# A change to a kernel

A Trainium2 kernel in raw Bass. Each change is traced through the code before it is run; then its result is given, and at the end why.

## The kernel

This version passes the check below. Lines that stand in the diff are not repeated here, as marked.

~~~python
import concourse.bass as bass
# ... lines 2 to 17 stand in the diff
V_LAG = 1
H_LAG = 3
# ... lines 20 to 69 stand in the diff
        now = [x for x in SHARES if x[0] <= u][-1]
        shares = dict(zip(("scalar", "tensor", "pool"), now[1:]))
        shares["vector"] = 1 - sum(shares.values())
        for by in owed:
            owed[by] += shares[by] * d["cols"]
        may = [by for by in owed if shares[by] > 0]
        if "tensor" in may and (u - last_sum < SUM_GAP or d["cols"] < BANK or u + SUM_GAP + H_LAG >= len(units)):
            may.remove("tensor")
        if u + 2 >= len(units):
            may = ["vector"]
        d["by"] = max(may, key=lambda by: owed[by])
        owed[d["by"]] -= d["cols"]
        if d["by"] == "tensor":
            last_sum = u
def pairwise_tower_kernel(nc, dense_ctx, ids, tables, param, W_top1, b_top1, W_top2, b_top2, W_top3, out):
# ... lines 85 to 92 stand in the diff
    H1, H2 = W_top2.shape
# ... lines 94 to 103 stand in the diff
        return done_by("pool", u) + done_by("tensor", u)
# ... lines 105 to 147 stand in the diff
        ring = [u for u in range(NU) if units[u]["by"] in by]
# ... lines 149 to 160 stand in the diff
        def ps(name, shape):
            return ctx.enter_context(nc.psum_tensor(name, shape, F32))
        def sem(name):
# ... lines 164 to 196 stand in the diff
        reduced_v = sem("reduced_v")
        summed = sem("summed")
        reduced_h = sem("reduced_h")
        reduced_s = sem("reduced_s")
# ... lines 201 to 207 stand in the diff
        y_done = sem("y_done")
        y_ready = sem("y_ready")
        stored = sem("stored")
        WEIGHTS = 16 * 6
        def slot(u):
            by = units[u]["by"]
            if by in ("pool", "tensor"):
                ring, slots, reduced, n = prod_h, H_SLOTS, reduced_h, prepared(u) - 1
            elif by == "vector":
                ring, slots, reduced, n = prod_v, V_SLOTS, reduced_v, done_by(by, u) - 1
            else:
                ring, slots, reduced, n = prod_s, A_SLOTS, reduced_s, done_by(by, u) - 1
# ... lines 220 to 243 stand in the diff
            sp.dma_start(w2[:], W_top2.rearrange("(m p) n -> p m n", p=P)).then_inc(weights_in, 16)
# ... lines 245 to 252 stand in the diff
        @block.gpsimd
        def _(pool):
            pool.memset(ident[:], 0.0).then_inc(ident_zero, 1)
            pool.wait_ge(ident_zero, 1)
# ... lines 257 to 273 stand in the diff
                    pool.tensor_tensor(p[:, :, 0, :], p[:, :, 0, :], p[:, :, 1, :], ALU.add).then_inc(halved, 1)
# ... lines 275 to 295 stand in the diff
                    pe.wait_ge(dense_in, 16)
                pe.wait_ge(reduced_v, done_by("vector", u))
                if prepared(u):
                    pe.wait_ge(reduced_h, prepared(u))
                if done_by("scalar", u):
                    pe.wait_ge(reduced_s, done_by("scalar", u))
                take_abank()
                for c in range(PER):
# ... lines 304 to 332 stand in the diff
                                         start=(x == 0), stop=(x == M2 - 1))
                last.then_inc(abank_full, 1)
            def sum_unit(u):
                pe.wait_ge(multiplied, u + 1)
                if summed_unit[0] is not None:
                    pe.wait_ge(reduced_h, prepared(summed_unit[0]))
                summed_unit[0] = u
                v = slot(u)[0].rearrange("p (q k f) -> p k q f", k=SUMS, f=E // SUMS)
                to = vbank[:, 0:units[u]["cols"] // SUMS].rearrange("p (q f) -> p q f", f=E // SUMS)
# ... lines 342 to 394 stand in the diff
                    last = pe.matmul(upsum[2][:, n, 0:PB], w2[:, m, n * P:(n + 1) * P], h1[:, s, m, :],
                                     start=(m == 0), stop=(m == M1 - 1))
                    if m == M1 - 1:
                        last.then_inc(l2_done, 1)
            for n in range(M2):
                pe.wait_ge(h2_ready, n + 1)
                last = pe.matmul(abank[0:1, 0:PB], w3[:, n:n + 1], h2[:, s, n, :], start=(n == 0), stop=(n == M2 - 1))
            last.then_inc(y_done, 1)
        @block.vector
        def _(dve):
            def reduce(u):
                d = units[u]
                ring, n, slots, reduced = slot(u)
                blocks = d["blocks"]
                if d["by"] == "pool":
                    dve.wait_ge(halved, done_by("pool", u))
                    v = ring.rearrange("p (q h f) -> p q h f", h=2, f=E // 2)[:, :, 0, :]
                    v = v.rearrange("p (c q) f -> p c q f", c=blocks)
                elif d["by"] == "tensor":
                    dve.wait_ge(summed, done_by("tensor", u))
                    v = vbank[:, 0:d["cols"] // SUMS].rearrange("p (c q f) -> p c q f", c=blocks, f=E // SUMS)
                else:
# ... lines 417 to 464 stand in the diff
                d = units[u]
                ring = slot(u)[0]
                act.wait_ge(multiplied, u + 1)
                for r in range(d["blocks"]):
                    for q in range(d["n"]):
                        at = (r * d["n"] + q) * E
# ... lines 471 to 490 stand in the diff
            act.wait_ge(y_done, 1)
            act.activation(yT[:, s * PB:(s + 1) * PB], abank[0:1, 0:PB], ACT.Copy).then_inc(y_ready, 1)
def kernel(**inputs):
    import numpy as np
    import concourse.bacc as bacc
    from concourse.bass_utils import run_bass_kernel_spmd
    nc = bacc.Bacc("TRN2", target_bir_lowering=False, num_devices=1)
    arrays = {}
    def give(name, a):
        a = np.ascontiguousarray(a)
        arrays[name] = a
        return nc.dram_tensor(name, a.shape, mybir.dt.from_np(a.dtype), kind="ExternalInput").ap()
    named = {n: give(n, inputs[n]) for n in ("dense_ctx", "ids", "W_top2")}
    for n in ("b_top1", "b_top2", "W_top3"):
        named[n] = give(n, np.asarray(inputs[n]).reshape(-1, P).T)
    B, N = inputs["ids"].shape
# ... lines 507 to 527 stand in the diff
    return r.results[0]["out"]
~~~

## The check

Each version is built for the chip and then run in the instruction-level simulator with its race detector on. The run must end, and the outputs must be finite and agree with the reference within bounds. A version can fail by a data race, a semaphore race, a deadlock, NaN or inf, wrong values, a read of memory that it has not written, or a refusal by the build. The simulator fills memory that was never written with NaN and refuses most reads of bytes that still belong to an earlier tile. The race detector takes semaphore waits and drains, with what follows from them, as order. Queue order serves between TensorE's matmuls and transposes, except in the row-tile case below; on another engine it does not order a compute instruction's write after an earlier compute instruction's read, whatever the distance. It also counts as data races, when nothing orders them, two engines on one PSUM bank and 32-partition quadrant, reads included; two matmuls from different row tiles of one tiling mode into one bank and quadrant; and two Pool instructions in which different Q7 cores both read or both write the same 16 partitions, the cores being counted from each operand's start partition. A wait on an engine's compute instruction covers its earlier compute instructions. Most reads of SBUF or PSUM bytes last written under another tensor's name are refused, padding included.

## Change 1, to the kernel above

~~~diff
--- before.py
+++ after.py
@@ -2,16 +2,18 @@
 from concourse import mybir
 from contextlib import ExitStack
 F32 = mybir.dt.float32
+F32R = mybir.dt.float32r
 U32 = mybir.dt.uint32
 ALU = mybir.AluOpType
 ACT = mybir.ActivationFunctionType
 AX_X = mybir.AxisListType.X
 P = 128
 BANK = 512
-PASSES = 1
 U_TILES = 3
 X_SLOTS = 4
-W_SLOTS = 3
+D_SLOTS = 2
+R_SLOTS = 2
+W_SLOTS = 6
 V_SLOTS = 3
 H_SLOTS = 4
 A_SLOTS = 3
@@ -20,50 +22,49 @@
 T_LAG = 2
 SUM_GAP = 4
 SUMS = 8
-TURN_BACK = 6
-GATHER_FROM, GATHER_STEP = 44, 1.6
-SHARES = [(0, 0.24, 0.2, 0.0), (130, 0.17, 0.16, 0.55)]
+AHEAD = 2
+LOW_AFTER = 2
+TURN_FROM, TURN_BACK, TURN_GAP = 24, 8, 3
+COPY_BACK = 5
+GATHER_FIRST, GATHER_BACK = 18, 18
+LAST_FIELDS = 2
+SHARES = [(0, 0.3, 0.15, 0.0), (50, 0.29, 0.14, 0.4), (150, 0.29, 0.14, 0.5)]
 def cut_units(N, E, BB):
-    units, couples = [], []
-    per = BB // PASSES
-    for s in range(PASSES):
-        at_z = 0
-        for k in range(N // 2 - 1, -1, -1):
-            couples.append({"s": s, "k": k, "first": len(units)})
-            chunks = []
-            for half in (0, 1):
-                i = 2 * k + half
-                j, mine = i + 1, []
-                while j < N:
-                    n = min(2 * BANK // E, N - j)
-                    mine.append((half, i, j, n))
-                    j += n
-                chunks.append(mine)
-            for t in range(max(len(c) for c in chunks)):
-                now = [c[t] for c in chunks if t < len(c)]
-                at = {}
-                for half, i, j, n in now:
-                    at[half] = at_z
-                    at_z += n
-                for c in range(s * per, (s + 1) * per):
-                    for half, i, j, n in now:
-                        two = per > 1 and n * E <= BANK
-                        if two and (c - s * per) % 2:
-                            continue
-                        units.append({"s": s, "q": len(couples) - 1, "half": half, "i": i, "j": j, "n": n, "c": c,
-                                      "blocks": 2 if two else 1, "w": (j - 2 * k - 1 - half) * E, "z": at[half],
-                                      "cols": n * E * (2 if two else 1)})
-            couples[-1]["end"] = len(units)
-    return units, couples
+    units, loads = [], []
+    most = 2 * BANK // E
+    parts = [(range(N - 2, LAST_FIELDS - 1, -1), [(0, BB)]),
+             (range(LAST_FIELDS - 1, -1, -1), [(c, BB // 2) for c in range(0, BB, BB // 2)])]
+    at_w = at_z = 0
+    for fields, sets in parts:
+        chunks = []
+        for i in fields:
+            j = i + 1
+            while j < N:
+                n = min(most, N - j)
+                if not chunks or loads[-1]["width"] + n * E > most * E:
+                    loads.append({"at": at_w, "width": 0, "first": None})
+                chunks.append({"i": i, "j": j, "n": n, "load": len(loads) - 1, "w": loads[-1]["width"], "z": at_z})
+                loads[-1]["width"] += n * E
+                at_w += n * E
+                at_z += n
+                j += n
+        for first, count in sets:
+            for chunk in chunks:
+                blocks = min(count, most // chunk["n"])
+                blocks = 4 if blocks >= 4 else 2 if blocks >= 2 else 1
+                for c in range(first, first + count, blocks):
+                    load = loads[chunk["load"]]
+                    load["first"] = len(units) if load["first"] is None else load["first"]
+                    load["end"] = len(units) + 1
+                    units.append(dict(chunk, c=c, blocks=blocks, cols=blocks * chunk["n"] * E))
+    return units, loads
 def pair_order(N, E, BB):
-    units, _ = cut_units(N, E, BB)
     order = {}
-    for d in units:
-        if d["s"] == 0:
-            for q in range(d["n"]):
-                order[d["z"] + q] = (d["i"], d["j"] + q)
+    for d in cut_units(N, E, BB)[0]:
+        for q in range(d["n"]):
+            order[d["z"] + q] = (d["i"], d["j"] + q)
     return [order[at] for at in range(len(order))]
-def share_units(units, E):
+def share_units(units):
     owed = {"scalar": 0.0, "tensor": 0.0, "pool": 0.0, "vector": 0.0}
     last_sum = -SUM_GAP
     for u, d in enumerate(units):
@@ -85,8 +86,8 @@
     B, N = ids.shape
     E = tables[0].shape[1]
     BB = B // P
-    PER = BB // PASSES
-    COUPLES = N // 2
+    HALVES = 2
+    PER = BB // HALVES
     NP = N * (N - 1) // 2
     DC = dense_ctx.shape[1]
     Z = NP + DC
@@ -94,10 +95,13 @@
     G = -(-Z // P)
     M1, M2 = H1 // P, H2 // P
     PB = PER * P
-    assert 2 * E == P and B % (P * PASSES) == 0 and N % 2 == 0
-    units, couples = cut_units(N, E, BB)
-    NU, NQ = len(units), len(couples)
-    share_units(units, E)
+    FIRST = N - 2
+    assert 2 * E == P and BB == 4 and B == BANK and M1 % 2 == 0 and M2 == 2
+    units, loads = cut_units(N, E, BB)
+    NU, NL = len(units), len(loads)
+    share_units(units)
+    begins = [min(u for u in range(NU) if units[u]["i"] == i) for i in range(N - 1)]
+    ends = [max(u for u in range(NU) if units[u]["i"] == i) + 1 for i in range(N - 1)]
     def done_by(engine, u):
         return sum(1 for x in units[:u + 1] if x["by"] == engine)
     def prepared(u):
@@ -105,43 +109,57 @@
     def rows_of(g):
         return min(P, Z - g * P)
     def group_end(s, g):
-        return max(u for u in range(NU) if units[u]["s"] == s and units[u]["z"] + DC < (g + 1) * P)
-    def width(q):
-        return (N - 1 - 2 * couples[q]["k"]) * E
+        return max(u for u in range(NU) if units[u]["c"] < (s + 1) * PER and units[u]["c"] + units[u]["blocks"] > s * PER
+                   and units[u]["z"] + DC < (g + 1) * P)
+    EARLY = sum(1 for g in range(G) if group_end(0, g) < begins[LAST_FIELDS - 1])
+    LATE = list(range(EARLY, G))
     bank_at = {}
     taken_up = set()
     def place(u, what):
         while u in taken_up:
             u += 1
         taken_up.add(u)
-        bank_at[min(u, NU)] = bank_at.get(min(u, NU), []) + [what]
+        bank_at[u] = bank_at.get(u, []) + [what]
         return u + 1
-    for q in range(1, NQ):
-        back = 0 if q < COUPLES // 2 else TURN_BACK
-        place(max(couples[q]["first"] - back, couples[q - 1]["first"] + (1 if back else 0)), ("x", q, 0))
-    LATE = []
-    for s in range(PASSES):
-        at = 0
-        for g in range(G):
-            at = max(at, group_end(s, g) + 8)
-            if s + 1 == PASSES and at >= NU - 8:
-                LATE.append(g)
-            else:
-                at = place(at, ("group", s, g))
-        if s + 1 < PASSES:
-            for m in range(M1):
-                at = place(at + 3, ("layer1", s, m))
-            at += 4
-            for m in range(M2):
-                at = place(at + 4, ("layer2", s, m))
-            place(at + 6, ("layer3", s, 0))
+    for i in range(FIRST - 1, -1, -1):
+        if i > TURN_FROM:
+            bank_at.setdefault(begins[i], []).extend([("x", i, 0), ("x_low", i, 0)])
+            taken_up.add(begins[i])
         else:
-            assert LATE and LATE[0] > 0
-            for m in range(M1):
-                at = place(at, ("part", s, m))
-    bank_order = [("x", 0, 0)] + [e for u in range(NU + 1) for e in bank_at.get(u, [])]
+            at = max(begins[i] - TURN_BACK, begins[i + 1] + 1)
+            at = place(at, ("x", i, 0))
+            place(min(at - 1 + TURN_GAP, begins[i] - 1), ("x_low", i, 0))
+    steps = sorted((u, n) for u in bank_at for n in range(len(bank_at[u])))
+    for (u, n), (v, m) in zip(steps, steps[1:]):
+        if bank_at[u][n][0] == "x":
+            assert bank_at[v][m] == ("x_low", bank_at[u][n][1], 0)
+            taken_up.update(range(u, v + 1))
+    at = [0, 0]
+    for g in range(EARLY):
+        for s in range(HALVES):
+            at[s] = place(max(at[s], group_end(s, g) + 8), ("group", s, g))
+    after = max(at)
+    for s in range(HALVES):
+        for m in range(0, M1, 2):
+            after = place(after, ("part", s, m))
+    assert after < group_end(0, G - 1)
+    after = 0
+    for g in LATE:
+        after = place(max(after, group_end(0, g) + H_LAG + 2), ("group", 0, g))
+    for m in range(0, M1, 2):
+        after = place(after, ("layer1", 0, m))
+    after = place(after, ("layer2", 0, 0))
+    place(after, ("layer3", 0, 0))
+    for u in [u for u in bank_at if u > NU]:
+        bank_at.setdefault(NU, []).extend(bank_at.pop(u))
+    bank_order = [("x", FIRST, 0), ("x_low", FIRST, 0)] + [e for u in range(NU + 1) for e in bank_at.get(u, [])]
     bank_count = {e: n + 1 for n, e in enumerate(bank_order)}
     EVENTS = len(bank_order)
+    split_at = {}
+    for w in range(AHEAD, NL):
+        first = loads[w - AHEAD]["first"]
+        split_at.setdefault(("high", first), []).append(w)
+        split_at.setdefault(("low", min(first + LOW_AFTER, loads[w]["first"] - 1)), []).append(w)
     sum_at = {u + T_LAG: u for u in range(NU) if units[u]["by"] == "tensor"}
     reduce_at = {}
     for by, lag, slots in ((("vector",), V_LAG, V_SLOTS), (("pool", "tensor"), H_LAG, H_SLOTS)):
@@ -149,12 +167,17 @@
         for n, u in enumerate(ring):
             after = min(u + lag, ring[n + slots] - 1) if n + slots < len(ring) else u + lag
             reduce_at.setdefault(min(after, NU - 1), []).append(u)
-    gathers = [(q, f, c) for q in range(NQ) for f in (2 * couples[q]["k"] + 1, 2 * couples[q]["k"])
-               for c in range(couples[q]["s"] * PER, (couples[q]["s"] + 1) * PER)]
-    early = N * PER
+    load_at, copy_at = {}, {}
+    for l in range(R_SLOTS, NL):
+        free = [u for (what, u), now in split_at.items() if what == "low" and l - R_SLOTS in now]
+        load_at.setdefault(max([0] + free), []).append(l)
+    for u in range(NU):
+        for what, i, _ in bank_at.get(u, []):
+            if what == "x":
+                copy_at.setdefault(u if i > TURN_FROM else max(u - COPY_BACK, begins[min(i + 2, FIRST)]), []).append(i)
     gather_at = {}
-    for n in range(early, len(gathers)):
-        gather_at.setdefault(min(int(GATHER_FROM + (n - early) * GATHER_STEP), NU - 1), []).append(n)
+    for f in range(N - 1 - GATHER_FIRST, -1, -1):
+        gather_at.setdefault(max(begins[f] - TURN_BACK - GATHER_BACK, 0), []).append(f)
     with ExitStack() as ctx:
         def sb(name, shape, dt=F32):
             return ctx.enter_context(nc.sbuf_tensor(name, shape, dt))
@@ -164,33 +187,39 @@
             return ctx.enter_context(nc.semaphore(name))
         rows_id = sb("rows_id", [P, BB, N], ids.dtype)
         emb = sb("emb", [P, BB, N, E])
-        xT = sb("xT", [P, X_SLOTS, PB])
-        w = sb("w", [P, W_SLOTS, (N - 1) * E])
+        twice = sb("twice", [P, D_SLOTS, BB, 2, E])
+        xT = sb("xT", [P, X_SLOTS, 2, B], F32R)
+        w_raw = sb("w_raw", [P, R_SLOTS, 2 * BANK])
+        w = sb("w", [P, W_SLOTS, 2 * BANK], F32R)
         prod_v = sb("prod_v", [P, V_SLOTS, 2 * BANK])
         prod_h = sb("prod_h", [P, H_SLOTS, 2 * BANK])
         prod_s = sb("prod_s", [P, A_SLOTS, 2 * BANK])
         z = sb("z", [P, BB, Z])
-        zT = sb("zT", [P, PASSES, G, PB])
+        zT = sb("zT", [P, HALVES, G, PB])
         w1 = sb("w1", [P, G, H1])
         w2 = sb("w2", [P, M1, H2])
         w3 = sb("w3", [P, M2])
         b1 = sb("b1", [P, M1])
         b2 = sb("b2", [P, M2])
-        h1 = sb("h1", [P, PASSES, M1, PB])
-        h2 = sb("h2", [P, PASSES, M2, PB])
+        h1 = sb("h1", [P, HALVES, M1, PB])
+        h2 = sb("h2", [P, HALVES, M2, PB])
         yT = sb("yT", [1, B])
         ident = sb("ident", [P, P])
+        minus = sb("minus", [P, P], F32R)
         upsum = [ps(f"upsum{t}", [P, 2, BANK]) for t in range(U_TILES)]
         abank = ps("abank", [P, BANK])
         vbank = ps("vbank", [P, BANK])
         ids_in = sem("ids_in")
         weights_in = sem("weights_in")
         dense_in = sem("dense_in")
-        gathered = [sem(f"gathered{q}") for q in range(NQ)]
-        w_in = [sem(f"w_in{t}") for t in range(W_SLOTS)]
+        gathered = [sem(f"gathered{f}") for f in range(N)]
+        copied = [sem(f"copied{s}") for s in range(D_SLOTS)]
+        raw_in = [sem(f"raw_in{s}") for s in range(R_SLOTS)]
         ident_zero = sem("ident_zero")
         ident_ready = sem("ident_ready")
-        x_ready = sem("x_ready")
+        minus_ready = sem("minus_ready")
+        high_ready = sem("high_ready")
+        low_ready = sem("low_ready")
         u_ready = sem("u_ready")
         multiplied = sem("multiplied")
         halved = sem("halved")
@@ -201,7 +230,6 @@
         abank_full = sem("abank_full")
         abank_free = sem("abank_free")
         l1_done = sem("l1_done")
-        h1_sum = sem("h1_sum")
         h1_ready = sem("h1_ready")
         l2_done = sem("l2_done")
         h2_ready = sem("h2_ready")
@@ -220,24 +248,33 @@
             return ring[:, n % slots, 0:units[u]["cols"]], n, slots, reduced
         def u_view(u):
             d = units[u]
-            if d["blocks"] == 2:
-                return upsum[u % U_TILES][:, :, 0:d["n"] * E]
-            return upsum[u % U_TILES][:].rearrange("p q w -> p (q w)")[:, 0:d["cols"]]
+            tile = upsum[u % U_TILES][:].rearrange("p q w -> p (q w)").rearrange("p (c w) -> p c w", c=d["blocks"])
+            return tile[:, :, 0:d["n"] * E]
         def z_view(u):
             d = units[u]
             return z[:, d["c"]:d["c"] + d["blocks"], DC + d["z"]:DC + d["z"] + d["n"]]
+        def wait_low(eng, l):
+            eng.wait_ge(low_ready, l + 1)
         block = ctx.enter_context(nc.Block())
         @block.sync
         def _(sp):
             sp.dma_start(rows_id[:], ids.rearrange("(c p) f -> p c f", p=P)).then_inc(ids_in, 16)
-            def load(q):
-                if q >= W_SLOTS:
-                    sp.wait_ge(u_ready, couples[q - W_SLOTS]["end"])
-                k = couples[q]["k"]
-                at = sum(N - 1 - 2 * x for x in range(COUPLES - 1, k, -1)) * E
-                sp.dma_start(w[:, q % W_SLOTS, 0:width(q)], param[:, at:at + width(q)]).then_inc(w_in[q % W_SLOTS], 16)
-            for q in range(W_SLOTS):
-                load(q)
+            def load(l):
+                if l >= R_SLOTS:
+                    wait_low(sp, l - R_SLOTS)
+                at, width = loads[l]["at"], loads[l]["width"]
+                for half in (0, E):
+                    sp.dma_start(w_raw[half:half + E, l % R_SLOTS, 0:width],
+                                 param[:, at:at + width]).then_inc(raw_in[l % R_SLOTS], 16)
+            def copy(i):
+                sp.wait_ge(gathered[i], 16 * BB)
+                n = FIRST - i
+                if n >= D_SLOTS:
+                    sp.wait_ge(abank_full, bank_count[("x", i + D_SLOTS, 0)])
+                for t in (0, 1):
+                    sp.dma_start(twice[:, n % D_SLOTS, :, t, :], emb[:, :, i, :]).then_inc(copied[n % D_SLOTS], 16)
+            for l in range(R_SLOTS):
+                load(l)
             sp.dma_start(z[:, :, 0:DC], dense_ctx.rearrange("(c p) d -> p c d", p=P)).then_inc(dense_in, 16)
             sp.dma_start(w1[:, 0:G - 1, :], W_top1[0:(G - 1) * P, :].rearrange("(g p) n -> p g n", p=P)).then_inc(weights_in, 16)
             sp.dma_start(w1[0:rows_of(G - 1), G - 1, :], W_top1[(G - 1) * P:Z, :]).then_inc(weights_in, 16)
@@ -245,8 +282,12 @@
             sp.dma_start(w3[:], W_top3).then_inc(weights_in, 16)
             sp.dma_start(b1[:], b_top1).then_inc(weights_in, 16)
             sp.dma_start(b2[:], b_top2).then_inc(weights_in, 16)
-            for q in range(W_SLOTS, NQ):
-                load(q)
+            copy(FIRST)
+            for u in range(NU):
+                for l in load_at.get(u, []):
+                    load(l)
+                for i in copy_at.get(u, []):
+                    copy(i)
             sp.wait_ge(y_ready, 1)
             sp.dma_start(out.rearrange("b o -> o b"), yT[:]).then_inc(stored, 16)
             sp.wait_ge(stored, 16)
@@ -257,17 +298,17 @@
             pool.affine_select(out=ident[:], in_=ident[:], compare_op=ALU.not_equal, fill=1.0, base=0,
                                pattern=[[-1, P]], channel_multiplier=1).then_inc(ident_ready, 1)
             pool.wait_ge(ids_in, 16)
-            def gather(n):
-                q, f, c = gathers[n]
-                pool.indirect_dma_start(
-                    emb[:, c, f, :], None, tables[f],
-                    bass.IndirectOffsetOnAxis(ap=rows_id[:, c, f:f + 1].bitcast(U32), axis=0),
-                ).then_inc(gathered[q], 16)
-            for n in range(early):
-                gather(n)
+            def gather(f):
+                for c in range(BB):
+                    pool.indirect_dma_start(
+                        emb[:, c, f, :], None, tables[f],
+                        bass.IndirectOffsetOnAxis(ap=rows_id[:, c, f:f + 1].bitcast(U32), axis=0),
+                    ).then_inc(gathered[f], 16)
+            for f in range(N - 1, N - 1 - GATHER_FIRST, -1):
+                gather(f)
             for u in range(NU):
-                for n in gather_at.get(u, []):
-                    gather(n)
+                for f in gather_at.get(u, []):
+                    gather(f)
                 if units[u]["by"] == "pool":
                     pool.wait_ge(multiplied, u + 1)
                     p = slot(u)[0].rearrange("p (q h f) -> p q h f", h=2, f=E // 2)
@@ -275,21 +316,26 @@
         @block.tensor
         def _(pe):
             pe.wait_ge(ident_ready, 1)
-            sums = [0]
             events = [0]
             summed_unit = [None]
             def take_abank():
                 if events[0]:
                     pe.wait_ge(abank_free, events[0])
                 events[0] += 1
-            def turn_x(q):
-                s, k = couples[q]["s"], couples[q]["k"]
-                pe.wait_ge(gathered[q], 16 * 2 * PER)
+            def turn_x(i):
+                n = FIRST - i
+                pe.wait_ge(copied[n % D_SLOTS], 32 * (n // D_SLOTS + 1))
                 take_abank()
-                for c in range(PER):
-                    last = pe.transpose(abank[:, c * P:(c + 1) * P],
-                                        emb[:, s * PER + c, 2 * k:2 * k + 2, :].rearrange("p i e -> p (i e)"), ident[:])
+                for c in range(BB):
+                    last = pe.matmul(abank[:, c * P:(c + 1) * P], twice[:, n % D_SLOTS, c].rearrange("p t e -> p (t e)"),
+                                     ident[:], start=(c == 0), stop=(c == BB - 1))
                 last.then_inc(abank_full, 1)
+            def turn_x_low(i):
+                if i == FIRST:
+                    pe.wait_ge(minus_ready, 1)
+                take_abank()
+                pe.matmul(abank[:], minus[:], xT[:, i % X_SLOTS, 0, :], start=False, stop=True,
+                          skip_group_check=True).then_inc(abank_full, 1)
             def turn_group(s, g):
                 u = group_end(s, g)
                 if g == 0:
@@ -304,29 +350,38 @@
                     last = pe.transpose(abank[0:rows_of(g), c * P:(c + 1) * P],
                                         z[:, s * PER + c, g * P:g * P + rows_of(g)], ident[:])
                 last.then_inc(abank_full, 1)
-            def layer1(to, s, m, groups):
-                for g in groups:
+            def layer1_late(to, s, m):
+                pe.matmul(to, ident[:], h1[:, s, m, :], start=True, stop=False)
+                for g in LATE:
                     last = pe.matmul(to, w1[0:rows_of(g), g, m * P:(m + 1) * P], zT[0:rows_of(g), s, g, :],
-                                     start=(g == groups[0]), stop=(g == groups[-1]))
+                                     start=False, stop=(g == LATE[-1]))
                 return last
             def fill_abank(what, s, m):
                 if what == "x":
                     turn_x(s)
                     return
+                if what == "x_low":
+                    turn_x_low(s)
+                    return
                 if what == "group":
                     turn_group(s, m)
                     return
-                if what in ("layer1", "part"):
+                if what == "part" and (s, m) == (0, 0):
                     pe.wait_ge(weights_in, WEIGHTS)
                 take_abank()
+                if what == "part":
+                    for n in (m, m + 1):
+                        for g in range(EARLY):
+                            last = pe.matmul(abank[:, (n - m) * PB:(n - m + 1) * PB], w1[:, g, n * P:(n + 1) * P],
+                                             zT[:, s, g, :], start=(g == 0), stop=(g == EARLY - 1))
                 if what == "layer1":
-                    last = layer1(abank[:, 0:PB], s, m, list(range(G)))
-                if what == "part":
-                    last = layer1(abank[:, 0:PB], s, m, list(range(LATE[0])))
+                    for n in (m, m + 1):
+                        last = layer1_late(abank[:, (n - m) * PB:(n - m + 1) * PB], s, n)
                 if what == "layer2":
-                    for x in range(M1):
-                        last = pe.matmul(abank[:, 0:PB], w2[:, x, m * P:(m + 1) * P], h1[:, s, x, :],
-                                         start=(x == 0), stop=(x == M1 - 1))
+                    for n in range(M2):
+                        for x in range(M1):
+                            last = pe.matmul(abank[:, n * PB:(n + 1) * PB], w2[:, x, n * P:(n + 1) * P],
+                                             h1[:, s, x, :], start=(x == 0), stop=(x == M1 - 1))
                 if what == "layer3":
                     for x in range(M2):
                         last = pe.matmul(abank[0:1, 0:PB], w3[:, x:x + 1], h2[:, s, x, :],
@@ -342,53 +397,39 @@
                 for k in range(SUMS):
                     last = pe.matmul(to, ident[:], v[:, k, :, :], start=(k == 0), stop=(k == SUMS - 1))
                 last.then_inc(summed, 1)
-            def begin(u):
+            turn_x(FIRST)
+            turn_x_low(FIRST)
+            for u in range(NU):
                 d = units[u]
-                if u == couples[d["q"]]["first"]:
-                    pe.wait_ge(abank_free, bank_count[("x", d["q"], 0)])
-                    pe.wait_ge(w_in[d["q"] % W_SLOTS], 16 * (d["q"] // W_SLOTS + 1))
+                for what, s, m in bank_at.get(u, []):
+                    fill_abank(what, s, m)
+                if u == begins[d["i"]]:
+                    pe.wait_ge(abank_free, bank_count[("x_low", d["i"], 0)])
+                if u == loads[d["load"]]["first"]:
+                    wait_low(pe, d["load"])
                 if u >= U_TILES:
                     pe.wait_ge(multiplied, u - U_TILES + 1)
-            def fill(u, bank):
-                d = units[u]
-                rows = slice(d["half"] * E, (d["half"] + 1) * E)
-                if d["blocks"] == 2:
-                    c, lo, hi = d["c"] + bank, 0, d["n"] * E
-                else:
-                    c, lo, hi = d["c"], bank * BANK, min((bank + 1) * BANK, d["cols"])
-                last = None
-                if hi > lo:
-                    last = pe.matmul(upsum[u % U_TILES][:, bank, 0:hi - lo],
-                                     xT[rows, d["q"] % X_SLOTS, (c % PER) * P:(c % PER + 1) * P],
-                                     w[rows, d["q"] % W_SLOTS, d["w"] + lo:d["w"] + hi], start=True, stop=True)
-                if bank == (1 if d["cols"] > BANK or d["blocks"] == 2 else 0):
-                    last.then_inc(u_ready, 1)
-            turn_x(0)
-            u = 0
-            while u < NU:
-                both = (u + 1 < NU and units[u + 1]["q"] == units[u]["q"] and units[u + 1]["half"] != units[u]["half"])
-                now = [u, u + 1] if both else [u]
-                for v in now:
-                    for what, s, m in bank_at.get(v, []):
-                        fill_abank(what, s, m)
-                for bank in (0, 1):
-                    for v in now:
-                        if bank == 0:
-                            begin(v)
-                        fill(v, bank)
-                for v in now:
-                    if v in sum_at:
-                        sum_unit(sum_at[v])
-                u += len(now)
+                view = u_view(u)
+                width = d["n"] * E
+                for c in range(d["blocks"]):
+                    for lo in range(0, width, BANK):
+                        hi = min(lo + BANK, width)
+                        rhs = w[:, d["load"] % W_SLOTS, d["w"] + lo:d["w"] + hi]
+                        for part in (0, 1):
+                            x = xT[:, d["i"] % X_SLOTS, part, (d["c"] + c) * P:(d["c"] + c + 1) * P]
+                            last = pe.matmul(view[:, c, lo:hi], x, rhs, start=(part == 0), stop=(part == 1))
+                last.then_inc(u_ready, 1)
+                if u in sum_at:
+                    sum_unit(sum_at[u])
             for what, s, m in bank_at.get(NU, []):
                 fill_abank(what, s, m)
-            s = PASSES - 1
+            s = HALVES - 1
             for g in LATE:
                 turn_group(s, g)
             pe.wait_ge(abank_free, events[0])
             pe.wait_ge(multiplied, NU)
             for m in range(M1):
-                layer1(upsum[m // 2][:, m % 2, 0:PB], s, m, LATE).then_inc(l1_done, 1)
+                layer1_late(upsum[m // 2][:, m % 2, 0:PB], s, m).then_inc(l1_done, 1)
             for m in range(M1):
                 pe.wait_ge(h1_ready, m + 1)
                 for n in range(M2):
@@ -417,48 +458,55 @@
                     dve.wait_ge(multiplied, u + 1)
                     v = ring.rearrange("p (c q f) -> p c q f", c=blocks, f=E)
                 dve.tensor_reduce(z_view(u), v, AX_X, ALU.add).then_inc(reduced, 1)
+            def make_low(l):
+                dve.wait_ge(high_ready, l + 1)
+                part = w[E:2 * E, l % W_SLOTS, 0:loads[l]["width"]]
+                dve.tensor_tensor(part, w_raw[E:2 * E, l % R_SLOTS, 0:loads[l]["width"]], part.bitcast(F32),
+                                  ALU.subtract).then_inc(low_ready, 1)
+            for l in range(AHEAD):
+                make_low(l)
+            dve.wait_ge(gathered[N - 1], 16 * BB)
             for u in range(NU):
                 d = units[u]
+                for l in split_at.get(("low", u), []):
+                    make_low(l)
                 ring, n, slots, reduced = slot(u)
                 if n >= slots:
                     dve.wait_ge(reduced, n - slots + 1)
                 dve.wait_ge(u_ready, u + 1)
                 f = emb[:, d["c"]:d["c"] + d["blocks"], d["j"]:d["j"] + d["n"], :].rearrange("p c j f -> p c (j f)")
-                if d["blocks"] == 2:
-                    to = ring.rearrange("p (c w) -> p c w", c=2)
-                else:
-                    to, f = ring, f[:, 0, :]
-                dve.tensor_tensor(to, u_view(u), f, ALU.mult).then_inc(multiplied, 1)
+                dve.tensor_tensor(ring.rearrange("p (c w) -> p c w", c=d["blocks"]), u_view(u), f,
+                                  ALU.mult).then_inc(multiplied, 1)
                 for x in reduce_at.get(u, []):
                     reduce(x)
-            s = PASSES - 1
-            dve.wait_ge(abank_free, bank_count[("part", s, M1 - 1)])
-            for m in range(M1):
-                dve.wait_ge(l1_done, m + 1)
-                dve.tensor_tensor(h1[:, s, m, :], upsum[m // 2][:, m % 2, 0:PB], h1[:, s, m, :], ALU.add).then_inc(h1_sum, 1)
         @block.scalar
         def _(act):
             events = [0]
+            def make_high(l):
+                act.wait_ge(raw_in[l % R_SLOTS], 32 * (l // R_SLOTS + 1))
+                if l >= W_SLOTS:
+                    act.wait_ge(u_ready, loads[l - W_SLOTS]["end"])
+                act.activation(w[:, l % W_SLOTS, 0:loads[l]["width"]], w_raw[:, l % R_SLOTS, 0:loads[l]["width"]],
+                               ACT.Copy).then_inc(high_ready, 1)
             def empty_abank(what, s, m):
                 events[0] += 1
+                if what == "x" and s + X_SLOTS <= FIRST:
+                    act.wait_ge(u_ready, ends[s + X_SLOTS])
+                act.wait_ge(abank_full, events[0])
                 if what == "x":
-                    q = s
-                    if q >= X_SLOTS:
-                        act.wait_ge(u_ready, couples[q - X_SLOTS]["end"])
-                    act.wait_ge(abank_full, events[0])
-                    act.activation(xT[:, q % X_SLOTS, :], abank[:, 0:PB], ACT.Copy).then_inc(abank_free, 1)
-                    return
-                if what in ("layer1", "part") and m == 0:
-                    act.wait_ge(weights_in, WEIGHTS)
-                act.wait_ge(abank_full, events[0])
+                    act.activation(xT[:, s % X_SLOTS, 0, :], abank[:], ACT.Copy).then_inc(abank_free, 1)
+                if what == "x_low":
+                    act.activation(xT[:, s % X_SLOTS, 1, :], abank[:], ACT.Copy).then_inc(abank_free, 1)
                 if what == "group":
                     act.activation(zT[0:rows_of(m), s, m, :], abank[0:rows_of(m), 0:PB], ACT.Copy).then_inc(abank_free, 1)
                 if what == "part":
-                    act.activation(h1[:, s, m, :], abank[:, 0:PB], ACT.Identity, bias=b1[:, m:m + 1]).then_inc(abank_free, 1)
+                    act.activation(h1[:, s, m, :], abank[:, 0:PB], ACT.Identity, bias=b1[:, m:m + 1])
+                    act.activation(h1[:, s, m + 1, :], abank[:, PB:2 * PB], ACT.Identity, bias=b1[:, m + 1:m + 2]).then_inc(abank_free, 1)
                 if what == "layer1":
-                    act.activation(h1[:, s, m, :], abank[:, 0:PB], ACT.Relu, bias=b1[:, m:m + 1]).then_inc(abank_free, 1)
+                    act.activation(h1[:, s, m:m + 2, :].rearrange("p m b -> p (m b)"), abank[:, 0:2 * PB], ACT.Relu).then_inc(abank_free, 1)
                 if what == "layer2":
-                    act.activation(h2[:, s, m, :], abank[:, 0:PB], ACT.Relu, bias=b2[:, m:m + 1]).then_inc(abank_free, 1)
+                    act.activation(h2[:, s, 0, :], abank[:, 0:PB], ACT.Relu, bias=b2[:, 0:1])
+                    act.activation(h2[:, s, 1, :], abank[:, PB:2 * PB], ACT.Relu, bias=b2[:, 1:2]).then_inc(abank_free, 1)
                 if what == "layer3":
                     act.activation(yT[:, s * PB:(s + 1) * PB], abank[0:1, 0:PB], ACT.Copy).then_inc(abank_free, 1)
             def reduce(u):
@@ -471,20 +519,27 @@
                         last = act.activation(ring[:, at:at + E], ring[:, at:at + E], ACT.Copy,
                                               accum_out=z[:, d["c"] + r, DC + d["z"] + q:DC + d["z"] + q + 1])
                 last.then_inc(reduced_s, 1)
-            empty_abank("x", 0, 0)
+            act.wait_ge(ident_ready, 1)
+            act.activation(minus[:], ident[:], ACT.Copy, scale=-1.0).then_inc(minus_ready, 1)
+            for l in range(AHEAD):
+                make_high(l)
+            empty_abank("x", FIRST, 0)
+            empty_abank("x_low", FIRST, 0)
             for u in range(NU):
+                for l in split_at.get(("high", u), []):
+                    make_high(l)
                 for what, s, m in bank_at.get(u, []):
                     empty_abank(what, s, m)
                 if units[u]["by"] == "scalar":
                     reduce(u)
             for what, s, m in bank_at.get(NU, []):
                 empty_abank(what, s, m)
-            s = PASSES - 1
+            s = HALVES - 1
             for g in LATE:
                 empty_abank("group", s, g)
             for m in range(M1):
-                act.wait_ge(h1_sum, m + 1)
-                act.activation(h1[:, s, m, :], h1[:, s, m, :], ACT.Relu).then_inc(h1_ready, 1)
+                act.wait_ge(l1_done, m + 1)
+                act.activation(h1[:, s, m, :], upsum[m // 2][:, m % 2, 0:PB], ACT.Relu).then_inc(h1_ready, 1)
             for n in range(M2):
                 act.wait_ge(l2_done, n + 1)
                 act.activation(h2[:, s, n, :], upsum[2][:, n, 0:PB], ACT.Relu, bias=b2[:, n:n + 1]).then_inc(h2_ready, 1)
@@ -507,21 +562,11 @@
     E = inputs["tbl_0"].shape[1]
     NP = N * (N - 1) // 2
     tables = [give(f"tbl_{f}", inputs[f"tbl_{f}"]) for f in range(N)]
-    def pair(i, j):
-        return i * (N - 1) - i * (i - 1) // 2 + j - i - 1
+    order = [i * (N - 1) - i * (i - 1) // 2 + j - i - 1 for i, j in pair_order(N, E, B // P)]
     w1 = np.asarray(inputs["W_top1"])
-    order = [pair(i, j) for i, j in pair_order(N, E, B // P)]
     named["W_top1"] = give("W_top1", np.concatenate([w1[NP:], w1[:NP][order]], axis=0))
     by_e = np.asarray(inputs["L0_rec_param"]).transpose(2, 1, 0)
-    parts = []
-    for k in range(N // 2 - 1, -1, -1):
-        part = np.zeros((2, E, N - 1 - 2 * k, E), by_e.dtype)
-        for half in (0, 1):
-            i = 2 * k + half
-            for j in range(i + 1, N):
-                part[half, :, j - i - 1, :] = by_e[:, pair(i, j), :]
-        parts.append(part.reshape(2 * E, -1))
-    param = give("param", np.concatenate(parts, axis=1))
+    param = give("param", by_e[:, order, :].reshape(E, -1))
     out = nc.dram_tensor("out", (B, 1), F32, kind="ExternalOutput").ap()
     pairwise_tower_kernel(nc, tables=tables, param=param, out=out, **named)
     r = run_bass_kernel_spmd(nc, [arrays], core_ids=[0])
~~~

### Trace

1. Hunks, in order.
- Constants: `F32R`, new slot counts (`W_SLOTS` 6, `R_SLOTS` 2, `D_SLOTS` 2), `SHARES`.
- `cut_units` now emits units and loads, one field per unit, with up to four blocks.
- Schedule: `begins`, `ends`, `EARLY`/`LATE`, the `x`/`x_low` pairs on `abank`, `split_at`, `load_at`, `copy_at`, `gather_at`.
- Buffers: `twice`, `w_raw`, `minus`; `xT` and `w` become F32R. Semaphores: `copied`, `raw_in`, `minus_ready`, `high_ready`, `low_ready`, and `gathered` per field.
- SP: two-half loads and copies. Pool: gathers by field.
- PE: `turn_x`, `turn_x_low`, `layer1_late`, pairs of layer groups in one bank, a K=128 unit loop.
- DVE: `make_low`; the final add is removed. ACT: `make_high`, `minus`, merged empties.
- Host: `param` becomes [E, NP*E].

2. Sizes. N is not printed. With E=64 the widest chunk is 16 fields. N=40 fits the constants, since fields 1 and 0 then give chunks 16,16,6 and 16,16,7. That is six loads, equal to `W_SLOTS`. The trips below use N=40, FIRST=38.

3. Arithmetic. `twice` puts x on partitions 0-63 and again on 64-127. `w` holds the rounded weight below and `w_raw - w` above. The K=128 product is x*(high+low), for x part 0 and then part 1. `order` follows z, and `at_w` and `at_z` advance together, so the host columns match.

4. `turn_x`: matmuls start at c=0 only. Per the Trainium skill's page on PSUM, that start clears the bank's bits, so c=1..3 overwrite their clear columns and set bits. `turn_x_low` with `start=False` and `minus` adds -high on all 512 columns, leaving x-high. Does another event intervene? i=23 gets x at b24+1 and low at b23-1=b24+3; i=13 gets x at b14+1 and low at b14+4; i=0 gets x at b1+1 and low at b1+4. Groups skip `taken_up.update(range(u, v + 1))`. Pairs are adjacent and the assert holds.

5. Does PE read `xT` part 0 before ACT writes it? `take_abank` waits for `abank_free` of all earlier events, including x. `minus` is read after `minus_ready`, and ACT writes it after `ident_ready`.

6. `xT` reuse: ACT waits `u_ready, ends[s + X_SLOTS]` before part 0; part 1 comes later behind the same wait. Those PE unit increments also follow the earlier low matmul. Fields 1 and 0 are used in both halves and nothing overwrites their slots afterwards.

7. `w_raw` and `w`. `load(2)` waits low_ready >= 1. DVE's low(0) waited for high(0), so both readers of slot 0 are finished. `raw_in[0]` climbs 32 per load, and the next load is issued only after the previous wait passed, so increments do not mix. high(6) waits `u_ready, loads[0]["end"]`, and PE had waited for low(0), which orders ACT's write over DVE's upper half. PE's `wait_low` covers the lower half through DVE's `high_ready` wait. The last six loads reuse slots of part-one loads only.

8. `make_low` operands: `w_raw[E:2E]` and `part` both start at partition 64, one quadrant, in SBUF. The in-place subtraction has identical input and output patterns. ACT and DVE write F32R and the matmul's two operands are both F32R. The printed lines show no mismatch.

9. `twice`: copy(36), n=2, waits abank_full for x of 38, so PE has read slot 0. Both DMAs add 16, and PE waits 32, later 64. `gathered[i]` at 64 precedes the source read. DVE reads fields j>i of `emb`: field 39 by its own wait, the others through u_ready, x_low, copied, gathered. That closes the removed wait on couples.

10. Deadlock by slots of time. Load 0 holds n=1..5 (15 fields, 6 units), load 1 begins at unit 6, load 2 at unit 10. At ACT u=0, high(2) needs load(2), which needs low(0), done before DVE's loop. high(3) at u=6 is similar. load(4) is issued at SP u=2 and waits low(2), which DVE runs at u=2 after unit 1. A copy at SP u=2 for PE's event at unit 2 therefore waits only on units 0 and 1. In general low(w-2) sits at most at first(w-2)-1, before ACT's high(w) at first(w-2). A copy sits no earlier than begins[i+2], where its awaited x has been issued. Gathers stand 26 units before begins, ahead of copies at 13 before or later. No cycle.

11. PE unit loop: 4 blocks have a 256-column stride with n at most 4; 2 blocks have 512 with n at most 8; one block spans two banks in pieces of 512. Each matmul stays in one bank. A second group in a bank starts after the first has stopped, so clearing bits loses no data. The DVE multiply has one PSUM input.

12. Groups. `group_end(s, g)` takes every unit touching the half. Late groups stand five units later; the h ring reduces at lag 3 (the cap `ring[n+4]-1` is at least u+3) and sums at lag 2. Both are done in time. A tensor unit near NU is barred by `u + SUM_GAP + H_LAG >= len(units)`.

13. Removed ACT wait on `weights_in`: does the `b1` read race? PE waits WEIGHTS at part (0,0), and ACT waits `abank_full` after it. Ordered. The first activation of a pair carries no increment, but the second one's covers it.

14. `layer1_late`: ident times h1 with start, then the late groups. The bias is already in h1, so the plain Relu is right. h1 is read after `abank_free`; ACT overwrites it after `abank_full` or `l1_done`. In the tail M1 is at most 4, since `upsum[2]` serves layer 2; each m has its own bank, so ACT's reads meet no PE write. `multiplied, NU` frees upsum. The removed DVE add leaves no waiter on `h1_sum`.

15. Events past NU: `bank_at.setdefault(NU, []).extend(...)` keeps insertion order, groups then layers, identical for PE and ACT. The list is built before `bank_order`.

16. Space with H1=512 and G=7: about 197 KB of about 208 KiB per partition, including emb 40,960, w 24,576 and xT 16,384. The margin is about 16 KB. PSUM is 6+1+1=8 banks. Semaphores stay below the 256 on the core, of which some are reserved.

17. Weighing. No race, cycle or unwritten read was found. The riskiest access is `turn_x_low`'s accumulation onto a bank that ACT has just read; it is closed by `take_abank` and the bits set in `turn_x`. What remains is builder treatment of the F32R operands, plus the unseen N. The forecast is a pass.

Verdict before the run: it passes the check (chance of passing: 80 in 100).

### Result

The version passed the check. It also gave the right result on a Trainium2 chip.

## Why change 1 passed

A near version failed with a data race:

~~~text
RaceCondition: Serialization hazard (Pool instruction with Q7 core 4 reading SBUF partitions 64-79 then Pool instruction with Q7 core 0 reading SBUF partitions 64-79): the earlier instruction completes at semaphore $130 >= 64 and engine Pool has only waited for $130 >= 0 when the current instruction issues; two Q7 cores both reading, or both writing, the same 16 SBUF partitions at the same time can corrupt data and hang the Pool engine (seen on trn2 hardware). Make the Pool engine wait for the earlier instruction's completion before it issues the current one.
Earlier instruction:
[cut]
~~~

From that version to this one (the hunks that bear on the fault; 5 others are left out):

~~~diff
--- before.py
+++ after.py
@@ -29,6 +29,5 @@
 GATHER_FIRST, GATHER_BACK = 18, 18
 LAST_FIELDS = 2
-SHARES = [(0, 0.3, 0.15, 0.0), (60, 0.27, 0.14, 0.06), (150, 0.27, 0.14, 0.1)]
-LOW_BY_POOL = 8
+SHARES = [(0, 0.3, 0.15, 0.0), (50, 0.29, 0.14, 0.4), (150, 0.29, 0.14, 0.5)]
 def cut_units(N, E, BB):
     units, loads = [], []
@@ -163,6 +161,4 @@
         split_at.setdefault(("high", first), []).append(w)
         split_at.setdefault(("low", min(first + LOW_AFTER, loads[w]["first"] - 1)), []).append(w)
-    def splits_by(pool, w):
-        return sum(1 for x in range(w + 1) if (x >= LOW_BY_POOL) == pool)
     sum_at = {u + T_LAG: u for u in range(NU) if units[u]["by"] == "tensor"}
     reduce_at = {}
@@ -224,6 +220,5 @@
         minus_ready = sem("minus_ready")
         high_ready = sem("high_ready")
-        low_by_v = sem("low_by_v")
-        low_by_p = sem("low_by_p")
+        low_ready = sem("low_ready")
         u_ready = sem("u_ready")
         multiplied = sem("multiplied")
@@ -260,10 +255,5 @@
             return z[:, d["c"]:d["c"] + d["blocks"], DC + d["z"]:DC + d["z"] + d["n"]]
         def wait_low(eng, l):
-            eng.wait_ge(low_by_p if l >= LOW_BY_POOL else low_by_v, splits_by(l >= LOW_BY_POOL, l))
-        def make_low(eng, l, done):
-            eng.wait_ge(high_ready, l + 1)
-            part = w[E:2 * E, l % W_SLOTS, 0:loads[l]["width"]]
-            eng.tensor_tensor(part, w_raw[E:2 * E, l % R_SLOTS, 0:loads[l]["width"]], part.bitcast(F32),
-                              ALU.subtract).then_inc(done, 1)
+            eng.wait_ge(low_ready, l + 1)
         block = ctx.enter_context(nc.Block())
         @block.sync
@@ -320,7 +310,4 @@
                 for f in gather_at.get(u, []):
                     gather(f)
-                for l in split_at.get(("low", u), []):
-                    if l >= LOW_BY_POOL:
-                        make_low(pool, l, low_by_p)
                 if units[u]["by"] == "pool":
                     pool.wait_ge(multiplied, u + 1)
@@ -468,12 +459,16 @@
                     v = ring.rearrange("p (c q f) -> p c q f", c=blocks, f=E)
                 dve.tensor_reduce(z_view(u), v, AX_X, ALU.add).then_inc(reduced, 1)
-            for l in range(min(AHEAD, LOW_BY_POOL)):
-                make_low(dve, l, low_by_v)
+            def make_low(l):
+                dve.wait_ge(high_ready, l + 1)
+                part = w[E:2 * E, l % W_SLOTS, 0:loads[l]["width"]]
+                dve.tensor_tensor(part, w_raw[E:2 * E, l % R_SLOTS, 0:loads[l]["width"]], part.bitcast(F32),
+                                  ALU.subtract).then_inc(low_ready, 1)
+            for l in range(AHEAD):
+                make_low(l)
             dve.wait_ge(gathered[N - 1], 16 * BB)
             for u in range(NU):
                 d = units[u]
                 for l in split_at.get(("low", u), []):
-                    if l < LOW_BY_POOL:
-                        make_low(dve, l, low_by_v)
+                    make_low(l)
                 ring, n, slots, reduced = slot(u)
                 if n >= slots:
~~~

The easiest place to break is the split of `w`. `make_low` must work on `w[E:2 * E, ...]` and `w_raw[E:2 * E, ...]`, whose start partition is 64.

In the near version, loads with `l >= LOW_BY_POOL` ran `make_low(pool, l, low_by_p)`. Pool's cores are counted from the operand's start, so core 0 reads partitions 64-79. In an instruction that starts at partition 0, core 4 reads them. The earlier instruction is cut from the message. It completes at 64, which equals `16 * BB`, so it is likely the last gather of a field, reading `rows_id`. Pool never waits on `gathered`, which fits the message's `>= 0`.

Here `make_low` calls `dve.tensor_tensor(...)` only. The printed Pool operands (`ident`, `rows_id`, `prod_h` through `slot(u)`) all start at partition 0, so each core keeps to its own partitions. `wait_low` follows a single `low_ready`.

The deciding rule comes from the message and the check: two Pool instructions may not have different cores reading the same 16 partitions with no wait or explicit drain between them. The Trainium skill's GPSIMD page says that consecutive Pool instructions are no barrier between cores. It warns of stale reads, not of this read-read case.

The trace in hindsight. The forecast was right. Steps 4, 7, 10 and 16 recount correctly; with N=40, DC=16 and 4-byte ids, space comes to 196,704 bytes, leaving about 16,100.

Step 8 came nearest to the deciding place: it notes that both `make_low` operands start at partition 64, but tests only the Vector quadrant rule. No step asks which Q7 cores Pool's instructions use, so the near version's risk was left unexamined rather than closed.

Step 2's N=40 is a guess, and steps 4, 10 and 16 rest on it. Step 12 leans on the group waits. The pass settles step 17's doubt about F32R operands, and the chip run also gave the right result.

To carry over. When elementwise work on a partition slice that starts above 0 moves to or from Pool, list the start partition of every Pool operand. Where starts differ and different cores both read or both write the same 16 partitions, look for a Pool wait on the earlier instruction's completion or an explicit drain, gathers included.
